# A change to a kernel

A Trainium2 kernel in Tile for eight cores. Each change is traced through the code before it is run; then its result is given, and at the end why.

## The inputs

From the reference program:

~~~python
kernel_name = 'mk_adaln_d1_jaxref_r8_cdbb3a'
~~~

The reference program's inputs, by name, type and shape, before any split over the cores:

~~~text
L0_attn_x: bfloat16 [4, 512, 256]
L0_attn_wq: bfloat16 [256, 256]
L0_attn_bq: bfloat16 [256]
L0_attn_wk: bfloat16 [256, 256]
L0_attn_bk: bfloat16 [256]
L0_attn_wv: bfloat16 [256, 256]
L0_attn_bv: bfloat16 [256]
L0_attn_wg: bfloat16 [256, 256]
L0_attn_bg: bfloat16 [256]
L0_attn_wo: bfloat16 [256, 256]
L0_attn_bo: bfloat16 [256]
L0_attn_gn_w: bfloat16 [256]
L0_attn_gn_b: bfloat16 [256]
L0_attn_gamma: bfloat16 [16]
L0_ffn_gate_kernel: bfloat16 [256, 8]
L0_ffn_w0_kernel: bfloat16 [8, 256, 512]
L0_ffn_w1_kernel: bfloat16 [8, 256, 512]
L0_ffn_wo_kernel: bfloat16 [8, 512, 256]
L0_c: bfloat16 [4, 256]
L0_wmod: bfloat16 [256, 1536]
~~~

## The kernel

This version passes the check below. Parts that the changes do not touch are left out, as marked.

~~~python
import concourse.bass as bass
import concourse.tile as tile
from concourse import mybir
from concourse.libnrt import (
    PhysicalAddress,
    get_dma_mask_from_physical,
    logical_to_physical_core_id,
)
F32 = mybir.dt.float32
BF = mybir.dt.bfloat16
I32 = mybir.dt.int32
U32 = mybir.dt.uint32
ALU = mybir.AluOpType
ACT = mybir.ActivationFunctionType
ENG = mybir.EngineType
EPS = 1e-5
C = 96
def input_shard_spec():
    b = ("core_a", "core_b")
    spec = {"L0_attn_x": (b, None, None), "L0_c": (b, None)}
    for n in ("wq", "wk", "wv", "wg"):
        spec["L0_attn_" + n] = (None, "hbm")
    for n in ("bq", "bk", "bv", "bg", "gn_w", "gn_b", "gamma"):
        spec["L0_attn_" + n] = ("hbm",)
    return spec
def kernel(tc, ins, outs):
    nc = tc.nc
    A = {k.replace("L0_", "").replace("attn_", "").replace("ffn_", "f_"): v[:] for k, v in ins.items()}
# ... lines 29 to 34 left out
    ):
        def wview(n):
            return A[n].rearrange("(k p) n -> p k n", p=128)
        g8 = cst.tile([8, 1], BF, name="g8")
        nc.gpsimd.dma_start(g8[:], A["gamma"].rearrange("(h o) -> h o", o=1), allow_slow_non_contiguous=True)
        ipar = cst.tile([128, 2], I32, name="ipar")
        nc.gpsimd.iota(ipar[:], pattern=[[0, 2]], base=0, channel_multiplier=1)
        GGr = act.tile([128, 2, 256], BF, name="GGr")
        abr = act.tile([128, 2], F32, name="abr")
        F = act.tile([128, 8, 512], BF, name="F")
        Fz = F[:].rearrange("p r n -> p (r n)").bitcast(U32)
        nc.gpsimd.memset(Fz[:], 0)
        early = cst.tile([1, 2], F32, name="early")
# ... lines 48 to 50 left out
        if True:
# ... lines 52 to 55 left out
            ):
                ps2cm = tc.psum_pool(name="ps2", bufs=1)
                ps2 = ps2cm.__enter__()
                cT = cst.tile([128, 2], BF, name="cT")
                nc.scalar.dma_start(cT[:], A["c"].rearrange("o (k p) -> p (o k)", p=128), allow_slow_non_contiguous=True)
                wmod = wts.tile([128, 2, 1536], BF, name="wmod")
                wmv = A["wmod"].rearrange("(k p) n -> p k n", p=128)
                nc.scalar.dma_start(wmod[:, :, 0:512], wmv[:, :, 0:512])
                xb = act.tile([128, 4, 256], BF, name="xb")
# ... lines 65 to 67 left out
                wqT = wts.tile([128, 2, 128], BF, name="wqT")
                wkv = wts.tile([128, 2, 256], BF, name="wkv")
                wgT = wts.tile([128, 2, 128], BF, name="wgT")
                nc.sync.dma_start(wkv[:, :, 0:128], wview("wk"))
                tz = cst.tile([8, 256], BF, name="tz")
                z8 = cst.tile([8, 128], F32, name="z8")
                td = nc.dram_tensor("tdecay", [8, 256], BF)
                D = cst.tile([128, 8, 128], BF, name="D")
# ... lines 76 to 78 left out
                zr = cst.tile([128, 128], F32, name="zr")
                brow = cst.tile([128, 256], BF, name="brow")
                ones = cst.tile([128, 128], BF, name="ones")
                cols = cst.tile([128, 6], BF, name="cols")
                colf = cst.tile([128, 6], F32, name="colf")
                gsrc = A["gamma"]
                def colload(eng, i, n):
                    eng.dma_start(cols[:, i:i + 1], A[n].rearrange("(p o) -> p o", o=1), allow_slow_non_contiguous=True)
                ident = cst.tile([128, 128], BF, name="ident")
                flip = cst.tile([128, 128], BF, name="flip")
                mhalf = cst.tile([128, 2], F32, name="mhalf")
                epsr = cst.tile([128, 1], F32, name="epsr")
                bob = cst.tile([128, 256], BF, name="bob")
                mpar = cst.tile([128, 2], F32, name="mpar")
# ... lines 93 to 102 left out
                st = act.tile([128, 4, 6], F32, name="st")
                mv = act.tile([128, 4, 2], F32, name="mv")
                rs = act.tile([128, 4], F32, name="rs")
                xn = act.tile([128, 4, 256], BF, name="xn")
                def lnstat(*ts):
                    for t in ts:
                        nc.vector.bn_stats(st[:, t, :], xb[:, t, :])
                    for t in ts:
                        nc.vector.bn_aggr(mv[:, t, :], st[:, t, :])
                def lnrstd(h):
                    ts = slice(2 * h, 2 * h + 2)
                    nc.vector.tensor_scalar(rs[:, ts], mv[:, ts, 1], EPS, None, ALU.add)
                    nc.gpsimd.tensor_tensor(rs[:, ts], rs[:, ts], mhalf[:], ALU.pow)
# ... lines 116 to 137 left out
                wo = wts.tile([128, 2, 256], BF, name="wo")
# ... lines 139 to 143 left out
                xo = act.tile([128, 2, 256], BF, name="xo")
                nc.sync.dma_start(xo[:], A["x"][0, bass.ds(hh * 256, 256), :].rearrange("(t p) d -> p t d", p=128))
                w0 = wts.tile([128, 8, 2, 512], BF, name="w0")
                w1 = wts.tile([128, 8, 2, 512], BF, name="w1")
                w2 = wts.tile([128, 8, 4, 256], BF, name="w2")
                gk = wts.tile([128, 2, 8], BF, name="gk")
                nc.sync.dma_start(bob[0:1, :], A["bo"].rearrange("(o n) -> o n", o=1))
                nc.sync.dma_start(gk[:], A["f_gate_kernel"].rearrange("(k p) n -> p k n", p=128))
                def wload(e):
                    nc.sync.dma_start(w0[:, e], A["f_w0_kernel"][e].rearrange("(k p) n -> p k n", p=128))
                    nc.sync.dma_start(w1[:, e], A["f_w1_kernel"][e].rearrange("(k p) n -> p k n", p=128))
                    nc.sync.dma_start(w2[:, e], A["f_wo_kernel"][e].rearrange("(k p) n -> p k n", p=128))
                for e in range(2):
                    wload(e)
                vb = act.tile([128, 4, 8 * 128 + 128], BF, name="vb")
                GG = act.tile([128, 2, 2, 256], BF, name="GG")
                ob = act.tile([128, 512], BF, name="ob")
                x1 = act.tile([128, 2, 256], F32, name="x1")
                x1h = act.tile([128, 2, 256], BF, name="x1h")
                x1l = act.tile([128, 2, 256], BF, name="x1l")
                sc = cst.tile([128, 2], BF, name="sc")
# ... lines 165 to 168 left out
                bd = cst.tile([128, 128], BF, name="bd")
                bda = cst.tile([128, 128], F32, name="bda")
                tri = cst.tile([128, 128], BF, name="tri")
                itc = cst.tile([128, C], BF, name="itc")
                it8 = cst.tile([128, 8], U32, name="it8")
                scb = cst.tile([128, 2, 128], BF, name="scb")
                modc = cst.tile([128, 8], F32, name="modc")
                def sel(t, v):
                    nc.gpsimd.memset(t[:], v)
                    tv = t[:].rearrange("p (a b) -> p a b", b=16)
                    nc.gpsimd.affine_select(out=tv, in_=tv, pattern=[[-16, 8], [0, 16]], compare_op=ALU.is_ge,
                                            fill=0.0, base=0, channel_multiplier=1)
                    nc.gpsimd.affine_select(out=tv, in_=tv, pattern=[[16, 8], [0, 16]], compare_op=ALU.is_ge,
                                            fill=0.0, base=15, channel_multiplier=-1)
                def vdiag(c):
                    return vb[:, c, 0:8 * 144].rearrange("p (h x) -> p h x", x=144)[:, :, 0:16]
                dk8 = D[:, :, 127]
                Dq = cst.tile([128, 128], F32, name="Dq")
                g128 = Dq[:, 127:128]
                bqe = cst.tile([128, 2], F32, name="bqe")
                hT = act.tile([128, 2, 512], BF, name="hT")
                qeo = act.tile([128, 2, 512], BF, name="qeo")
                qd = act.tile([128, 512], BF, name="qd")
                kT = act.tile([128, 512], BF, name="kT")
                kd = act.tile([128, 3, 128], BF, name="kd")
                sb_ = act.tile([128, 3, 128], BF, name="sb_")
                st2 = act.tile([128, 4, 6], F32, name="st2")
                gab = act.tile([128, 512], F32, name="gab")
                gsg = act.tile([128, 512], F32, name="gsg")
                wos = wts.tile([128, 2, 256], BF, name="wos")
                bog = act.tile([128, 256], BF, name="bog")
                pr = ps1.tile([128, 512], F32, name="pr")
                prs = [pr[:, 128 * c:128 * c + 128] for c in range(3)]
                am = [act.tile([128, 8, 128], BF, name="am%d" % c) for c in range(4)]
                s3 = [act.tile([128, 512], BF, name="s3%d" % c) for c in range(4)]
                hs_ = [slice(0, 256), slice(256, 512)]
                def warm(n):
                    for i in range(n):
                        nc.tensor.matmul(pr[:, 0:256].rearrange("p (a n) -> p a n", a=2), ones[:],
                                         ones[:].unsqueeze(1).to_broadcast([128, 2, 128]), start=True, stop=True)
                def modcols(j0, offs):
                    pm = pp.tile([128, 4], F32, name="pm%d" % j0, tag="pp")
                    for j, off in enumerate(offs):
                        for k in range(2):
                            nc.tensor.matmul(pm[:, j:j + 1], wmod[:, k, off:off + 128], sc[:, k:k + 1],
                                             start=(k == 0), stop=(k == 1))
                    return pm
                def modcols_evac(j0, pm):
                    nc.vector.tensor_copy(modc[:, j0:j0 + 2], pm[:, 0:2])
                    nc.vector.tensor_scalar_add(modc[:, j0 + 2:j0 + 4], pm[:, 2:4], 1.0)
                def norm(h):
                    for u in (2 * h, 2 * h + 1):
                        nc.vector.tensor_scalar(xn[:, u, :], xb[:, u, :], mv[:, u, 0:1], rs[:, u:u + 1], ALU.subtract, ALU.mult)
                def transp(h):
                    pt = [pp.tile([128, 256], F32, name="pt%d%d" % (h, k), tag="pp") for k in range(2)]
                    for k in range(2):
                        for t in range(2):
                            nc.tensor.matmul(pt[k][:, t * 128:(t + 1) * 128], xn[:, 2 * h + t, k * 128:(k + 1) * 128], flip[:], start=True, stop=True)
                    nc.scalar.activation(hT[:, 0, hs_[h]], pt[0][:], ACT.Identity, bias=modc[:, 0:1], scale=modc[:, 2:3])
                    nc.vector.tensor_scalar(hT[:, 1, hs_[h]], pt[1][:], modc[:, 3:4], modc[:, 1:2], ALU.mult, ALU.add)
                def rev(a):
                    return bass.AP(a.tensor, a.offset + 127, [list(a.ap[0]), [128, 2], [-1, 128]])
                def projk(h):
                    pk = pp.tile([128, 256], F32, name="pk%d" % h, tag="pp")
                    for k in range(2):
                        nc.tensor.matmul(pk[:], wkv[:, k, 0:128], hT[:, k, hs_[h]], start=(k == 0), stop=(k == 1))
                    nc.vector.tensor_scalar(kT[:, hs_[h]], pk[:], colf[:, 1:2], None, ALU.add)
                def projq(h):
                    pq = pp.tile([128, 256], F32, name="pq%d" % h, tag="pp")
                    for k in range(2):
                        nc.tensor.matmul(pq[:].rearrange("p (c n) -> p c n", c=2), wqT[:, k, :], rev(hT[:, k, hs_[h]]), start=(k == 0), stop=(k == 1))
                    return pq
                def qmask(h, par, pq):
                    if h and par:
                        nc.vector.tensor_scalar(qeo[:, par, hs_[h]], pq[:], mpar[:, par:par + 1], bqe[:, par:par + 1], ALU.mult, ALU.add)
                    else:
                        nc.scalar.activation(qeo[:, par, hs_[h]], pq[:], ACT.Identity, bias=bqe[:, par:par + 1], scale=mpar[:, par:par + 1])
                def qdec(h, pq):
                    n0 = 1 - h
                    nc.vector.scalar_tensor_tensor(qd[:, h * 256 + n0 * 128:h * 256 + 256].rearrange("p (c n) -> p c n", n=128),
                                                   pq[:, n0 * 128:256].rearrange("p (c n) -> p c n", n=128),
                                                   colf[:, 0:1], Dq[:].unsqueeze(1).to_broadcast([128, 2 - n0, 128]), ALU.add, ALU.mult)
                def projkv(c):
                    pkv = pp.tile([128, 256], F32, name="pkv%d" % c, tag="pp")
                    o = 0 if c < 3 else 128
                    for k in range(2):
                        nc.tensor.matmul(pkv[:, o:256], hT[:, k, c * 128:(c + 1) * 128], wkv[:, k, o:256], start=(k == 0), stop=False)
                    nc.tensor.matmul(pkv[:, o:256], ones[:], brow[:, o:256], start=False, stop=True)
                    if c < 3:
                        nc.vector.tensor_tensor(kd[:, c, :].rearrange("p (h x) -> p h x", x=16), pkv[:, 0:128].rearrange("p (h x) -> p h x", x=16),
                                                dk8.unsqueeze(2).to_broadcast([128, 8, 16]), ALU.mult)
                    nc.scalar.activation(vdiag(c), pkv[:, 128:256].rearrange("p (h x) -> p h x", x=16), ACT.Copy)
                def projg(h):
                    pg = pp.tile([128, 256], F32, name="pg%d" % h, tag="pp")
                    for k in range(2):
                        nc.tensor.matmul(pg[:].rearrange("p (c n) -> p c n", c=2), wgT[:, k, :], rev(hT[:, k, hs_[h]]), start=(k == 0), stop=(k == 1))
                    nc.scalar.activation(GG[:, h, 1, :], pg[:], ACT.Silu, bias=colf[:, 3:4])
                def state(c):
                    pu = pp.tile([128, 128], F32, name="pu%d" % c, tag="pp")
                    nc.tensor.matmul(pu[:], kd[:, c, :], vdiag(c), start=True, stop=True)
                    if c == 0:
                        nc.vector.tensor_tensor(sb_[:, 0, :], pu[:], bd[:], ALU.mult)
                    else:
                        um = rot.tile([128, 128], F32, name="um")
                        nc.vector.tensor_tensor(um[:], pu[:], bd[:], ALU.mult)
                        nc.vector.scalar_tensor_tensor(sb_[:, c, :], sb_[:, c - 1, :], g128, um[:], ALU.mult, ALU.add)
                def scores(c):
                    cs = slice(c * 128, (c + 1) * 128)
                    pA = ps2.tile([128, 2, 512], F32, name="psA%d" % c, tag="sA")
                    pB = ps2.tile([128, 2, 512], F32, name="psB%d" % c, tag="sB")
                    for i in range(4):
                        r = slice(32 * i, 32 * i + 32)
                        nc.tensor.matmul((pA, pB)[i // 2][:, i % 2, 0:256].rearrange("p (a n) -> p a n", a=2), kT[r, cs], qeo[r, :, cs], start=True, stop=True,
                                         tile_position=(32 * i, 0))
                    return pA, pB
                def maskA(c, pA):
                    nc.vector.tensor_tensor(am[c][:, 0:4, :].rearrange("p (i a) n -> p i (a n)", a=2), pA[:, :, 0:256],
                                            D[:, 0:4, :].rearrange("p (i a) n -> p i (a n)", a=2), ALU.mult)
                def maskB(c, pB, h0=4):
                    b = (h0 - 4) // 2
                    nc.scalar.activation(s3[c][:, b * 256:].rearrange("p (i m) -> p i m", i=2 - b), pB[:, b:2, 0:256], ACT.Copy)
                    nc.gpsimd.tensor_tensor(am[c][:, h0:8, :].rearrange("p a n -> p (a n)"), s3[c][:, b * 256:], D[:, h0:8, :].rearrange("p a n -> p (a n)"), ALU.mult)
                def retn(c):
                    cs = slice(c * 128, (c + 1) * 128)
                    pr = prs[c]
                    if c:
                        nc.tensor.matmul(pr, sb_[:, c - 1, :], qd[:, cs], start=True, stop=False)
                    for h in range(8):
                        nc.tensor.matmul(pr, vb[:, c, h * 128:(h + 1) * 128], am[c][:, h, :], start=(c == 0 and h == 0), stop=(h == 7))
                    nc.vector.bn_stats(st2[:, c, :], pr)
                def sqmean(a, b):
                    s3v = st2[:, a:b, :].rearrange("p c (h s) -> p (c h) s", s=3)
                    nc.vector.scalar_tensor_tensor(s3v[:, :, 0], s3v[:, :, 1], 64.0, s3v[:, :, 1], ALU.mult, ALU.mult)
                    if a == 0:
                        nc.vector.tensor_scalar(st2[:, 0, 0:1], st2[:, 0, 0:1], 512.0 * EPS, None, ALU.add)
                def gprod(a, b):
                    h = a // 2
                    g = slice(a % 2 * 128, a % 2 * 128 + (b - a) * 128)
                    src = prs[3] if a == 3 else pr[:, a * 128:b * 128]
                    nc.vector.tensor_tensor(GG[:, h, 0, g], src, GG[:, h, 1, g], ALU.mult)
                def modrow(g):
                    gs = slice(g * 256, g * 256 + 256)
                    off = (512, 1280)[g]
                    pgm = pp.tile([128, 256], F32, name="pgm%d" % g, tag="pp")
                    for k in range(2):
                        nc.tensor.matmul(pgm[:], scb[:, k, :], wmod[:, k, off:off + 256], start=(k == 0), stop=(k == 1))
                    nc.scalar.activation(gab[:, gs], pgm[:], ACT.Abs, scale=2.0)
                    nc.scalar.activation(gsg[:, gs], pgm[:], ACT.Copy)
                def modrow_sign(g, part=None):
                    gs = slice(g * 256, g * 256 + 256)
                    if part != 1:
                        nc.vector.tensor_scalar(gsg[:, gs], gsg[:, gs], 0.0, 0.5, ALU.is_ge, ALU.subtract)
                    if part != 0:
                        nc.vector.scalar_tensor_tensor(gab[:, gs], gab[:, gs], 0.5, gsg[:, gs], ALU.max, ALU.mult)
# ... lines 323 to 383 left out
                pas = [ps3.tile([128, 256], F32, name="pa%d" % t)[:] for t in range(2)]
                pxt = [ps3.tile([128, 256], F32, name="pxt0")[:]]
                px1 = ps3.tile([128, 512], F32, name="pxt1")
# ... lines 387 to 400 left out
                pst = pp.tile([128, 24], F32, name="pst", tag="pp")
# ... lines 402 to 405 left out
                ab = act.tile([128, 4], F32, name="ab")
                gm = act.tile([128, 3], F32, name="gm")
# ... lines 408 to 420 left out
                def pair(dst, src, sem):
                    for arm in tc.SwitchCoreId([ENG.Pool]):
                        peer = arm.logical ^ 1
                        pp_ = logical_to_physical_core_id(peer, arm.node_id_4)
                        pa = PhysicalAddress.from_phys(pp_, node_id=arm.node_id_4)
                        mask = get_dma_mask_from_physical(arm.pa.phys, pp_)
                        cc.remote_dma(dst, src(peer % 2), remote_sem=sem, pid=pa.pnc, routing_id=pa.rid, dma_engine_mask=mask)
                        if sem is cc.sems[1]:
                            for sm, d in ((cc.sems[0], GGr), (sem, abr)):
                                cc.wait_inc(sm, bin(mask).count("1"), acquire=[d[:]])
                pair(GGr[:], lambda q: GG[:, q, :, :], cc.sems[0])
                gks = wts.tile([128, 2, 8], BF, name="gks")
                sbb = wts.tile([128, 2, 128], BF, name="sbb")
                rc = act.tile([128, 2, 8], F32, name="rc")
# ... lines 435 to 443 left out
                prc = pp.tile([128, 2, 8], F32, name="prc", tag="pp")
# ... lines 445 to 449 left out
                Gn = act.tile([128, 2, 256], BF, name="Gn")
                gb_ = act.tile([128, 2, 256], BF, name="gb")
                GGf = GG[:].rearrange("p h j n -> p (h j n)")
                def gnorm(i, raw, gate, v):
                    nc.vector.tensor_scalar(gb_[:, i, :], gate, v[:, 1:2], None, ALU.mult)
                    nc.vector.scalar_tensor_tensor(Gn[:, i, :], raw, v[:, 0:1], gb_[:, i, :], ALU.mult, ALU.add)
# ... lines 456 to 465 left out
                pl = pp.tile([128, 2, 8], F32, name="pl", tag="pp")
                st3 = act.tile([128, 2, 6], F32, name="st3")
                mv3 = act.tile([128, 2, 2], F32, name="mv3")
                rs3 = act.tile([128, 2], F32, name="rs3")
                nmr = act.tile([128, 2], F32, name="nmr")
                xn2 = act.tile([128, 2, 256], BF, name="xn2")
                x1T = act.tile([128, 2, 256], BF, name="x1T")
                lg = act.tile([128, 2, 8], F32, name="lg")
                mc = act.tile([128, 2, 8], F32, name="mc")
# ... lines 475 to 510 left out
                m8 = act.tile([128, 2, 8], F32, name="m8")
                i8 = act.tile([128, 2, 8], U32, name="i8")
# ... lines 513 to 516 left out
                eq = act.tile([128, 2, 2, 8], BF, name="eq")
                nc.vector.tensor_tensor(eq[:], it8[:].unsqueeze(1).unsqueeze(1).to_broadcast([128, 2, 2, 8]),
                                        i8[:, :, 0:2].unsqueeze(3).to_broadcast([128, 2, 2, 8]), ALU.is_equal)
                psr = pp.tile([128, 2, 8], F32, name="psr", tag="pp")
# ... lines 521 to 525 left out
                sel = act.tile([128, 2, 8], BF, name="sel")
                nc.vector.tensor_tensor(sel[:], eq[:, :, 0, :], eq[:, :, 1, :], ALU.add)
                warm(6)
                cnt = act.tile([128, 1], I32, name="cnt")
                xgm = act.tile([128, 1], F32, name="xgm")
                dm = act.tile([128, 2], F32, name="dm")
                nc.vector.tensor_tensor(dm[:], m8[:, :, 0], m8[:, :, 1], ALU.subtract)
                th = act.tile([128, 2], F32, name="th")
                nc.scalar.activation(th[:], dm[:], ACT.Tanh, scale=0.5)
                slot = act.tile([128, 2, 8], F32, name="slot")
                nc.vector.tensor_tensor(slot[:], psr[:], sel[:], ALU.mult)
                nc.vector.tensor_reduce(xgm[:], psr[:, 1, :], mybir.AxisListType.X, ALU.max)
                nc.vector.tensor_copy(cnt[:], xgm[:])
                ps3cm.__exit__(None, None, None)
            with (
                tc.psum_pool(name="pq", bufs=2) as pq,
                tc.manual_schedule(),
            ):
                h2T = act.tile([128, 2, 256], BF, name="h2T")
                SPLIT = {2: 0, 4: 3}
                CH = {0: 0, 1: 1, 3: 2, 5: 3, 6: 4, 7: 5}
                P = act.tile([128, 2, 6, 128], BF, name="P")
                Pw = act.tile([128, 2, 6, 128], BF, name="Pw")
                comb = act.tile([128, 2, 8], F32, name="comb")
                w12 = act.tile([128, 2, 2], F32, name="w12")
                eqw = act.tile([128, 2, 2, 8], F32, name="eqw")
                def pv(T, t, e):
                    if e in SPLIT:
                        return T[:, t, SPLIT[e]:SPLIT[e] + 3, C:128]
                    return T[:, t, CH[e], 0:C]
                def itv(e):
                    return itc[:].rearrange("p (a b) -> p a b", a=3) if e in SPLIT else itc[:]
                def pbuild(*es):
                    for e in es:
                        for t in range(2):
                            nc.vector.tensor_scalar(pv(P, t, e), itv(e), slot[:, t, e:e + 1], None, ALU.is_equal)
                def weights():
                    nc.vector.tensor_scalar(w12[:, :, 0], th[:], 0.5, 0.5, ALU.mult, ALU.add)
                    nc.vector.tensor_scalar(w12[:, :, 1], th[:], -0.5, 0.5, ALU.mult, ALU.add)
                    nc.vector.tensor_tensor(eqw[:].rearrange("p t j e -> p (t j) e"), eq[:].rearrange("p t j e -> p (t j) e"),
                                            w12[:].rearrange("p t j -> p (t j)").unsqueeze(2).to_broadcast([128, 4, 8]), ALU.mult)
                    nc.vector.tensor_tensor(comb[:], eqw[:, :, 0, :], eqw[:, :, 1, :], ALU.add)
                def pwbuild(*es):
                    for e in es:
                        for t in range(2):
                            nc.vector.tensor_scalar(pv(Pw, t, e), itv(e), slot[:, t, e:e + 1], comb[:, t, e:e + 1], ALU.is_equal, ALU.mult)
                xgT = act.tile([128, 2, 8, C], BF, name="xgT")
                PT = act.tile([128, 6, 256], BF, name="PT")
                po = [pq.tile([128, 256], F32, name="po%d" % t, tag="o") for t in range(2)]
                ysb = act.tile([128, 6, 256], BF, name="ysb")
                inters = {}
                def gath(*es):
                    a = es[0]
                    for k, tag in ((0, "a"), (1, "b")):
                        pg_ = pq.tile([128, len(es), C], F32, name="pg%d%d" % (a, k), tag=tag)
                        for i, e in enumerate(es):
                            o = pg_[:, i, :].rearrange("p (a b) -> p a b", a=3) if e in SPLIT else pg_[:, i, :]
                            for t in range(2):
                                nc.tensor.matmul(o, xn2[:, t, k * 128:(k + 1) * 128], pv(P, t, e), start=(t == 0), stop=(t == 1))
                        dst = xgT[:, k, a:a + len(es), :]
                        if k == 0:
                            nc.scalar.activation(dst, pg_[:], ACT.Identity, bias=modc[:, 4 + k:5 + k], scale=modc[:, 6 + k:7 + k])
                        else:
                            nc.vector.tensor_scalar(dst, pg_[:], modc[:, 6 + k:7 + k], modc[:, 4 + k:5 + k], ALU.mult, ALU.add)
                def resid():
                    for t in range(2):
                        nc.tensor.matmul(po[t][:], ident[:], x1h[:, t, :], start=True, stop=False)
                        nc.tensor.matmul(po[t][:], ident[:], x1l[:, t, :], start=False, stop=False)
                def ptr(g):
                    ptt = pq.tile([128, 3, 256], BF, name="ptt%d" % g, tag="y")
                    for j in range(3):
                        for t in range(2):
                            nc.tensor.transpose(ptt[:, j, t * 128:(t + 1) * 128], Pw[:, t, 3 * g + j, :], ident[:])
                    nc.scalar.activation(PT[:, 3 * g:3 * g + 3, :], ptt[:], ACT.Copy)
                def ffn(e):
                    p0 = pq.tile([128, 4, C], F32, name="p0%d" % e, tag="a")
                    p1 = pq.tile([128, 4, C], F32, name="p1%d" % e, tag="b")
                    for w, p in ((w0, p0), (w1, p1)):
                        for m in range(4):
                            for k in range(2):
                                nc.tensor.matmul(p[:, m, :], w[:, e, k, m * 128:(m + 1) * 128], xgT[:, k, e, :], start=(k == 0), stop=(k == 1))
                    s0 = rot.tile([128, 4, C], BF, name="s0%d" % e, tag="s0")
                    nc.scalar.activation(s0[:], p0[:], ACT.Silu)
                    inters[e] = rot.tile([128, 4, C], BF, name="in%d" % e, tag="inter")
                    nc.vector.tensor_tensor(inters[e][:], p1[:], s0[:], ALU.mult)
                def yout(e):
                    py = pq.tile([C, 256], F32, name="py%d" % e, tag="y")
                    for m in range(4):
                        nc.tensor.matmul(py[:], inters[e][:, m, :], w2[:, e, m, :], start=(m == 0), stop=(m == 3))
                    if e in SPLIT:
                        for c in range(3):
                            r = slice(32 * c, 32 * c + 32)
                            nc.vector.tensor_tensor(ysb[C:128, SPLIT[e] + c, :], py[r, :], gab[r, 256:512], ALU.mult)
                    else:
                        nc.vector.tensor_tensor(ysb[0:C, CH[e], :], py[:], gab[0:C, 256:512], ALU.mult)
                def cmb(t, *chs):
                    for c in chs:
                        nc.tensor.matmul(po[t][:], PT[:, c, t * 128:(t + 1) * 128], ysb[:, c, :], start=False, stop=(c == 5))
                R = 32
                def more():
                    P2 = act.tile([128, 2, 8, R], BF, name="P2")
                    Pw2 = act.tile([128, 2, 8, R], BF, name="Pw2")
                    xg2 = act.tile([128, 2, 8, R], BF, name="xg2")
                    it2 = act.tile([128, R], BF, name="it2")
                    nc.vector.tensor_scalar(it2[:], itc[:, 0:R], float(C), None, ALU.add)
                    for t in range(2):
                        for e in range(8):
                            nc.vector.tensor_scalar(P2[:, t, e, :], it2[:], slot[:, t, e:e + 1], None, ALU.is_equal)
                    for k, tag in ((0, "a"), (1, "b")):
                        pg_ = pq.tile([128, 8, R], F32, name="pgr%d" % k, tag=tag)
                        for t in range(2):
                            nc.tensor.matmul(pg_[:], xn2[:, t, k * 128:(k + 1) * 128], P2[:, t, :, :], start=(t == 0), stop=(t == 1))
                        nc.scalar.activation(xg2[:, k], pg_[:], ACT.Identity, bias=modc[:, 4 + k:5 + k], scale=modc[:, 6 + k:7 + k])
                    for t in range(2):
                        for e in range(8):
                            nc.vector.tensor_scalar(Pw2[:, t, e, :], it2[:], slot[:, t, e:e + 1], comb[:, t, e:e + 1], ALU.is_equal, ALU.mult)
                    for e in range(8):
                        p0 = pq.tile([128, 4, R], F32, name="rp0%d" % e, tag="a")
                        p1 = pq.tile([128, 4, R], F32, name="rp1%d" % e, tag="b")
                        for w, p in ((w0, p0), (w1, p1)):
                            for m in range(4):
                                for k in range(2):
                                    nc.tensor.matmul(p[:, m, :], w[:, e, k, m * 128:(m + 1) * 128], xg2[:, k, e, :], start=(k == 0), stop=(k == 1))
                        s0 = rot.tile([128, 4, R], BF, name="rs0%d" % e, tag="rs0")
                        nc.scalar.activation(s0[:], p0[:], ACT.Silu)
                        i2 = rot.tile([128, 4, R], BF, name="ri%d" % e, tag="ri")
                        nc.vector.tensor_tensor(i2[:], p1[:], s0[:], ALU.mult)
                        ptt = pq.tile([R, 256], BF, name="rpt%d" % e, tag="y")
                        for t in range(2):
                            nc.tensor.transpose(ptt[:, t * 128:(t + 1) * 128], Pw2[:, t, e, :], ident[:])
                        pts = rot.tile([R, 256], BF, name="rps%d" % e, tag="rps")
                        nc.scalar.activation(pts[:], ptt[:], ACT.Copy)
                        py = pq.tile([R, 256], F32, name="rpy%d" % e, tag="y")
                        for m in range(4):
                            nc.tensor.matmul(py[:], i2[:, m, :], w2[:, e, m, :], start=(m == 0), stop=(m == 3))
                        y2 = rot.tile([R, 256], BF, name="ry%d" % e, tag="ry")
                        nc.vector.tensor_tensor(y2[:], py[:], gab[0:R, 256:512], ALU.mult)
                        for t in range(2):
                            nc.tensor.matmul(po[t][:], pts[:, t * 128:(t + 1) * 128], y2[:], start=False, stop=False)
                def dense():
                    cov = act.tile([128, 2, 8], F32, name="cov")
                    nc.vector.tensor_scalar(cov[:], slot[:], float(C + R) + 0.5, None, ALU.is_ge)
                    nc.vector.tensor_tensor(cov[:], cov[:], comb[:], ALU.mult)
                    for t in range(2):
                        pt2 = pq.tile([128, 2, 128], BF, name="pt2%d" % t, tag="y")
                        for k in range(2):
                            nc.tensor.transpose(pt2[:, k, :], xn2[:, t, k * 128:(k + 1) * 128], ident[:])
                        for k in range(2):
                            nc.vector.tensor_scalar(h2T[:, k, t * 128:(t + 1) * 128], pt2[:, k, :], modc[:, 6 + k:7 + k], modc[:, 4 + k:5 + k], ALU.mult, ALU.add)
                    with tc.For_i(0, 8) as e:
                        inter = rot.tile([128, 4, 256], BF, name="fint", tag="fint")
                        for m in range(4):
                            p0 = pq.tile([128, 256], F32, name="fp0%d" % m, tag="a")
                            p1 = pq.tile([128, 256], F32, name="fp1%d" % m, tag="b")
                            for w, p in ((w0, p0), (w1, p1)):
                                for k in range(2):
                                    nc.tensor.matmul(p[:], w[:, bass.ds(e, 1), k, m * 128:(m + 1) * 128].rearrange("p o n -> p (o n)"), h2T[:, k, :],
                                                     start=(k == 0), stop=(k == 1))
                            s0 = rot.tile([128, 256], BF, name="fs0%d" % m, tag="fs0")
                            nc.scalar.activation(s0[:], p0[:], ACT.Silu)
                            nc.vector.tensor_tensor(inter[:, m, :], p1[:], s0[:], ALU.mult)
                        for t in range(2):
                            py = pq.tile([128, 256], F32, name="fpy%d" % t, tag="y")
                            for m in range(4):
                                nc.tensor.matmul(py[:], inter[:, m, t * 128:(t + 1) * 128], w2[:, bass.ds(e, 1), m, :].rearrange("p o n -> p (o n)"),
                                                 start=(m == 0), stop=(m == 3))
                            yg = rot.tile([128, 256], BF, name="fyg%d" % t, tag="fyg")
                            nc.vector.scalar_tensor_tensor(yg[:], py[:], cov[:, t, bass.ds(e, 1)], gab[:, 256:512], ALU.mult, ALU.mult)
                            nc.tensor.matmul(po[t][:], ident[:], yg[:], start=False, stop=False)
                def overflow():
                    with tc.If(nv > C, preferred_fallthrough_block=False):
                        more()
                        with tc.If(nv > C + R, preferred_fallthrough_block=False):
                            dense()
                pbuild(0)
                gath(0)
                pbuild(1)
                gath(1)
                resid()
                ffn(0)
                pbuild(2, 3)
                nv = nc.values_load(cnt[127:128, 0:1], min_val=0, max_val=256)
                gath(2, 3)
                weights()
                modrow_sign(1, 1)
                ffn(1)
                yout(0)
                pbuild(4, 5)
                gath(4, 5)
                ffn(2)
                yout(1)
                pwbuild(0, 1, 2, 3)
                pbuild(6, 7)
                ffn(3)
                yout(2)
                gath(6, 7)
                ptr(0)
                ffn(4)
                yout(3)
                cmb(0, 0, 1)
                pwbuild(4, 5, 6, 7)
                ffn(5)
                yout(4)
                cmb(0, 2)
                ptr(1)
                ffn(6)
                yout(5)
                ffn(7)
                yout(6)
                cmb(0, 3)
                yout(7)
                cmb(0, 4)
                overflow()
                cmb(0, 5)
                nc.scalar.activation(ob[:, 0:256], po[0][:], ACT.Copy)
                cmb(1, 0, 1, 2, 3, 4, 5)
                nc.scalar.activation(ob[:, 256:512], po[1][:], ACT.Copy)
# ... lines 743 to 746 left out
                def m_of(r):
                    return get_dma_mask_from_physical(logical_to_physical_core_id(root + r, arm.node_id_4),
                                                      logical_to_physical_core_id(root, arm.node_id_4))
# ... lines 750 to 764 left out
~~~

## The check

Each version is built for the chip and then run in the instruction-level simulator with its race detector on. The run must end, and the outputs must be finite and agree with the reference within bounds. A version can fail by a data race, a semaphore race, a deadlock, NaN or inf, wrong values, a read of memory that it has not written, or a refusal by the build. The simulator fills memory that was never written with NaN and refuses most reads of bytes that still belong to an earlier tile. Tile gives a tile its slot at its first write; tiles of one tag take their slots in the order in which the code first writes them, while other ready work may be reordered; a deadlock over slots is found when the kernel is built.

## Change 1, to the kernel above

~~~diff
--- before.py
+++ after.py
@@ -527,6 +527,7 @@
                 nc.vector.tensor_tensor(sel[:], eq[:, :, 0, :], eq[:, :, 1, :], ALU.add)
                 warm(6)
                 cnt = act.tile([128, 1], I32, name="cnt")
+                cnt8 = act.tile([128, 8], I32, name="cnt8")
                 xgm = act.tile([128, 1], F32, name="xgm")
                 dm = act.tile([128, 2], F32, name="dm")
                 nc.vector.tensor_tensor(dm[:], m8[:, :, 0], m8[:, :, 1], ALU.subtract)
@@ -534,16 +535,15 @@
                 nc.scalar.activation(th[:], dm[:], ACT.Tanh, scale=0.5)
                 slot = act.tile([128, 2, 8], F32, name="slot")
                 nc.vector.tensor_tensor(slot[:], psr[:], sel[:], ALU.mult)
-                nc.vector.tensor_reduce(xgm[:], psr[:, 1, :], mybir.AxisListType.X, ALU.max)
-                nc.vector.tensor_copy(cnt[:], xgm[:])
+                nc.scalar.activation(cnt8[:], psr[:, 1, :], ACT.Copy)
                 ps3cm.__exit__(None, None, None)
             with (
                 tc.psum_pool(name="pq", bufs=2) as pq,
                 tc.manual_schedule(),
             ):
                 h2T = act.tile([128, 2, 256], BF, name="h2T")
-                SPLIT = {2: 0, 4: 3}
-                CH = {0: 0, 1: 1, 3: 2, 5: 3, 6: 4, 7: 5}
+                SPLIT = {3: 0, 4: 3}
+                CH = {0: 0, 1: 1, 2: 2, 5: 3, 6: 4, 7: 5}
                 P = act.tile([128, 2, 6, 128], BF, name="P")
                 Pw = act.tile([128, 2, 6, 128], BF, name="Pw")
                 comb = act.tile([128, 2, 8], F32, name="comb")
@@ -559,16 +559,22 @@
                     for e in es:
                         for t in range(2):
                             nc.vector.tensor_scalar(pv(P, t, e), itv(e), slot[:, t, e:e + 1], None, ALU.is_equal)
+                def pbuild3(a, c):
+                    for t in range(2):
+                        nc.gpsimd.tensor_tensor(P[:, t, c:c + 3, 0:C], itc[:].unsqueeze(1).to_broadcast([128, 3, C]),
+                                                slot[:, t, a:a + 3].unsqueeze(2).to_broadcast([128, 3, C]), ALU.is_equal)
                 def weights():
                     nc.vector.tensor_scalar(w12[:, :, 0], th[:], 0.5, 0.5, ALU.mult, ALU.add)
                     nc.vector.tensor_scalar(w12[:, :, 1], th[:], -0.5, 0.5, ALU.mult, ALU.add)
                     nc.vector.tensor_tensor(eqw[:].rearrange("p t j e -> p (t j) e"), eq[:].rearrange("p t j e -> p (t j) e"),
                                             w12[:].rearrange("p t j -> p (t j)").unsqueeze(2).to_broadcast([128, 4, 8]), ALU.mult)
                     nc.vector.tensor_tensor(comb[:], eqw[:, :, 0, :], eqw[:, :, 1, :], ALU.add)
-                def pwbuild(*es):
-                    for e in es:
-                        for t in range(2):
-                            nc.vector.tensor_scalar(pv(Pw, t, e), itv(e), slot[:, t, e:e + 1], comb[:, t, e:e + 1], ALU.is_equal, ALU.mult)
+                def pwbuild(a, sp, c):
+                    for t in range(2):
+                        nc.gpsimd.tensor_tensor(Pw[:, t, c:c + 3, 0:C], P[:, t, c:c + 3, 0:C],
+                                                comb[:, t, a:a + 3].unsqueeze(2).to_broadcast([128, 3, C]), ALU.mult)
+                        nc.gpsimd.tensor_tensor(pv(Pw, t, sp), pv(P, t, sp),
+                                                comb[:, t, sp:sp + 1].unsqueeze(2).to_broadcast([128, 3, C // 3]), ALU.mult)
                 xgT = act.tile([128, 2, 8, C], BF, name="xgT")
                 PT = act.tile([128, 6, 256], BF, name="PT")
                 po = [pq.tile([128, 256], F32, name="po%d" % t, tag="o") for t in range(2)]
@@ -587,10 +593,9 @@
                             nc.scalar.activation(dst, pg_[:], ACT.Identity, bias=modc[:, 4 + k:5 + k], scale=modc[:, 6 + k:7 + k])
                         else:
                             nc.vector.tensor_scalar(dst, pg_[:], modc[:, 6 + k:7 + k], modc[:, 4 + k:5 + k], ALU.mult, ALU.add)
-                def resid():
+                def resid(part, start):
                     for t in range(2):
-                        nc.tensor.matmul(po[t][:], ident[:], x1h[:, t, :], start=True, stop=False)
-                        nc.tensor.matmul(po[t][:], ident[:], x1l[:, t, :], start=False, stop=False)
+                        nc.tensor.matmul(po[t][:], ident[:], part[:, t, :], start=start, stop=False)
                 def ptr(g):
                     ptt = pq.tile([128, 3, 256], BF, name="ptt%d" % g, tag="y")
                     for j in range(3):
@@ -621,112 +626,69 @@
                 def cmb(t, *chs):
                     for c in chs:
                         nc.tensor.matmul(po[t][:], PT[:, c, t * 128:(t + 1) * 128], ysb[:, c, :], start=False, stop=(c == 5))
-                R = 32
-                def more():
-                    P2 = act.tile([128, 2, 8, R], BF, name="P2")
-                    Pw2 = act.tile([128, 2, 8, R], BF, name="Pw2")
-                    xg2 = act.tile([128, 2, 8, R], BF, name="xg2")
-                    it2 = act.tile([128, R], BF, name="it2")
-                    nc.vector.tensor_scalar(it2[:], itc[:, 0:R], float(C), None, ALU.add)
-                    for t in range(2):
-                        for e in range(8):
-                            nc.vector.tensor_scalar(P2[:, t, e, :], it2[:], slot[:, t, e:e + 1], None, ALU.is_equal)
-                    for k, tag in ((0, "a"), (1, "b")):
-                        pg_ = pq.tile([128, 8, R], F32, name="pgr%d" % k, tag=tag)
-                        for t in range(2):
-                            nc.tensor.matmul(pg_[:], xn2[:, t, k * 128:(k + 1) * 128], P2[:, t, :, :], start=(t == 0), stop=(t == 1))
-                        nc.scalar.activation(xg2[:, k], pg_[:], ACT.Identity, bias=modc[:, 4 + k:5 + k], scale=modc[:, 6 + k:7 + k])
-                    for t in range(2):
-                        for e in range(8):
-                            nc.vector.tensor_scalar(Pw2[:, t, e, :], it2[:], slot[:, t, e:e + 1], comb[:, t, e:e + 1], ALU.is_equal, ALU.mult)
-                    for e in range(8):
-                        p0 = pq.tile([128, 4, R], F32, name="rp0%d" % e, tag="a")
-                        p1 = pq.tile([128, 4, R], F32, name="rp1%d" % e, tag="b")
-                        for w, p in ((w0, p0), (w1, p1)):
-                            for m in range(4):
-                                for k in range(2):
-                                    nc.tensor.matmul(p[:, m, :], w[:, e, k, m * 128:(m + 1) * 128], xg2[:, k, e, :], start=(k == 0), stop=(k == 1))
-                        s0 = rot.tile([128, 4, R], BF, name="rs0%d" % e, tag="rs0")
-                        nc.scalar.activation(s0[:], p0[:], ACT.Silu)
-                        i2 = rot.tile([128, 4, R], BF, name="ri%d" % e, tag="ri")
-                        nc.vector.tensor_tensor(i2[:], p1[:], s0[:], ALU.mult)
-                        ptt = pq.tile([R, 256], BF, name="rpt%d" % e, tag="y")
-                        for t in range(2):
-                            nc.tensor.transpose(ptt[:, t * 128:(t + 1) * 128], Pw2[:, t, e, :], ident[:])
-                        pts = rot.tile([R, 256], BF, name="rps%d" % e, tag="rps")
-                        nc.scalar.activation(pts[:], ptt[:], ACT.Copy)
-                        py = pq.tile([R, 256], F32, name="rpy%d" % e, tag="y")
-                        for m in range(4):
-                            nc.tensor.matmul(py[:], i2[:, m, :], w2[:, e, m, :], start=(m == 0), stop=(m == 3))
-                        y2 = rot.tile([R, 256], BF, name="ry%d" % e, tag="ry")
-                        nc.vector.tensor_tensor(y2[:], py[:], gab[0:R, 256:512], ALU.mult)
-                        for t in range(2):
-                            nc.tensor.matmul(po[t][:], pts[:, t * 128:(t + 1) * 128], y2[:], start=False, stop=False)
-                def dense():
-                    cov = act.tile([128, 2, 8], F32, name="cov")
-                    nc.vector.tensor_scalar(cov[:], slot[:], float(C + R) + 0.5, None, ALU.is_ge)
-                    nc.vector.tensor_tensor(cov[:], cov[:], comb[:], ALU.mult)
-                    for t in range(2):
-                        pt2 = pq.tile([128, 2, 128], BF, name="pt2%d" % t, tag="y")
-                        for k in range(2):
-                            nc.tensor.transpose(pt2[:, k, :], xn2[:, t, k * 128:(k + 1) * 128], ident[:])
-                        for k in range(2):
-                            nc.vector.tensor_scalar(h2T[:, k, t * 128:(t + 1) * 128], pt2[:, k, :], modc[:, 6 + k:7 + k], modc[:, 4 + k:5 + k], ALU.mult, ALU.add)
-                    with tc.For_i(0, 8) as e:
-                        inter = rot.tile([128, 4, 256], BF, name="fint", tag="fint")
-                        for m in range(4):
-                            p0 = pq.tile([128, 256], F32, name="fp0%d" % m, tag="a")
-                            p1 = pq.tile([128, 256], F32, name="fp1%d" % m, tag="b")
-                            for w, p in ((w0, p0), (w1, p1)):
-                                for k in range(2):
-                                    nc.tensor.matmul(p[:], w[:, bass.ds(e, 1), k, m * 128:(m + 1) * 128].rearrange("p o n -> p (o n)"), h2T[:, k, :],
-                                                     start=(k == 0), stop=(k == 1))
-                            s0 = rot.tile([128, 256], BF, name="fs0%d" % m, tag="fs0")
-                            nc.scalar.activation(s0[:], p0[:], ACT.Silu)
-                            nc.vector.tensor_tensor(inter[:, m, :], p1[:], s0[:], ALU.mult)
-                        for t in range(2):
-                            py = pq.tile([128, 256], F32, name="fpy%d" % t, tag="y")
-                            for m in range(4):
-                                nc.tensor.matmul(py[:], inter[:, m, t * 128:(t + 1) * 128], w2[:, bass.ds(e, 1), m, :].rearrange("p o n -> p (o n)"),
-                                                 start=(m == 0), stop=(m == 3))
-                            yg = rot.tile([128, 256], BF, name="fyg%d" % t, tag="fyg")
-                            nc.vector.scalar_tensor_tensor(yg[:], py[:], cov[:, t, bass.ds(e, 1)], gab[:, 256:512], ALU.mult, ALU.mult)
-                            nc.tensor.matmul(po[t][:], ident[:], yg[:], start=False, stop=False)
                 def overflow():
                     with tc.If(nv > C, preferred_fallthrough_block=False):
-                        more()
-                        with tc.If(nv > C + R, preferred_fallthrough_block=False):
-                            dense()
-                pbuild(0)
+                        cov = act.tile([128, 2, 8], F32, name="cov")
+                        nc.vector.tensor_scalar(cov[:], slot[:], float(C) + 0.5, None, ALU.is_ge)
+                        nc.vector.tensor_tensor(cov[:], cov[:], comb[:], ALU.mult)
+                        for t in range(2):
+                            pt2 = pq.tile([128, 2, 128], BF, name="pt2%d" % t, tag="y")
+                            for k in range(2):
+                                nc.tensor.transpose(pt2[:, k, :], xn2[:, t, k * 128:(k + 1) * 128], ident[:])
+                            for k in range(2):
+                                nc.vector.tensor_scalar(h2T[:, k, t * 128:(t + 1) * 128], pt2[:, k, :], modc[:, 6 + k:7 + k], modc[:, 4 + k:5 + k], ALU.mult, ALU.add)
+                        with tc.For_i(0, 8) as e:
+                            ne = nc.values_load(cnt8[127:128, bass.ds(e, 1)], min_val=0, max_val=256)
+                            with tc.If(ne > C):
+                                inter = rot.tile([128, 4, 256], BF, name="fint", tag="fint")
+                                for m in range(4):
+                                    p0 = pq.tile([128, 256], F32, name="fp0%d" % m, tag="a")
+                                    p1 = pq.tile([128, 256], F32, name="fp1%d" % m, tag="b")
+                                    for w, p in ((w0, p0), (w1, p1)):
+                                        for k in range(2):
+                                            nc.tensor.matmul(p[:], w[:, bass.ds(e, 1), k, m * 128:(m + 1) * 128].rearrange("p o n -> p (o n)"), h2T[:, k, :],
+                                                             start=(k == 0), stop=(k == 1))
+                                    s0 = rot.tile([128, 256], BF, name="fs0%d" % m, tag="fs0")
+                                    nc.scalar.activation(s0[:], p0[:], ACT.Silu)
+                                    nc.vector.tensor_tensor(inter[:, m, :], p1[:], s0[:], ALU.mult)
+                                for t in range(2):
+                                    py = pq.tile([128, 256], F32, name="fpy%d" % t, tag="y")
+                                    for m in range(4):
+                                        nc.tensor.matmul(py[:], inter[:, m, t * 128:(t + 1) * 128], w2[:, bass.ds(e, 1), m, :].rearrange("p o n -> p (o n)"),
+                                                         start=(m == 0), stop=(m == 3))
+                                    yg = rot.tile([128, 256], BF, name="fyg%d" % t, tag="fyg")
+                                    nc.vector.scalar_tensor_tensor(yg[:], py[:], cov[:, t, bass.ds(e, 1)], gab[:, 256:512], ALU.mult, ALU.mult)
+                                    nc.tensor.matmul(po[t][:], ident[:], yg[:], start=False, stop=False)
+                resid(x1h, True)
+                pbuild(0, 1)
                 gath(0)
-                pbuild(1)
                 gath(1)
-                resid()
+                pbuild3(5, 3)
+                pbuild(2, 3)
                 ffn(0)
-                pbuild(2, 3)
-                nv = nc.values_load(cnt[127:128, 0:1], min_val=0, max_val=256)
+                nc.vector.tensor_reduce(xgm[:], cnt8[:], mybir.AxisListType.X, ALU.max)
+                nc.vector.tensor_copy(cnt[:], xgm[:])
                 gath(2, 3)
                 weights()
+                ffn(1)
+                nv = nc.values_load(cnt[127:128, 0:1], min_val=0, max_val=256)
+                pbuild(4)
                 modrow_sign(1, 1)
-                ffn(1)
                 yout(0)
-                pbuild(4, 5)
                 gath(4, 5)
+                pwbuild(0, 3, 0)
                 ffn(2)
                 yout(1)
-                pwbuild(0, 1, 2, 3)
-                pbuild(6, 7)
                 ffn(3)
                 yout(2)
                 gath(6, 7)
+                pwbuild(5, 4, 3)
                 ptr(0)
                 ffn(4)
                 yout(3)
-                cmb(0, 0, 1)
-                pwbuild(4, 5, 6, 7)
                 ffn(5)
                 yout(4)
-                cmb(0, 2)
+                cmb(0, 0, 1, 2)
                 ptr(1)
                 ffn(6)
                 yout(5)
@@ -735,6 +697,7 @@
                 cmb(0, 3)
                 yout(7)
                 cmb(0, 4)
+                resid(x1l, False)
                 overflow()
                 cmb(0, 5)
                 nc.scalar.activation(ob[:, 0:256], po[0][:], ACT.Copy)
~~~

### Trace

1. The hunks, in order.
 - `cnt8` [128,8] I32 is added to `act` (32 bytes per partition).
 - `tensor_reduce` and `tensor_copy` into `xgm`/`cnt` leave the first block. ScalarE now copies `psr[:, 1, :]` (PSUM) to `cnt8`.
 - `SPLIT` becomes {3:0, 4:3}, and `CH` gives expert 2 chunk 2.
 - `pbuild3` is added: GpSimd writes three chunks of `P`, columns 0:96.
 - `pwbuild` moves to GpSimd as a product of `P` and `comb`.
 - `resid` is split in two: x1h with start, x1l without.
 - `more` is removed. The dense path starts at C and gains an inner `If` on `cnt8[127, e]`.
 - The schedule is reordered; tags "o", "a", "b", "y" remain.

2. Is `cnt8` legal and written before its reads? `nc.scalar.activation(cnt8[:], psr[:, 1, :], ACT.Copy)` reads F32 PSUM on ScalarE and writes 4-byte SBUF. The values are integer counts up to 256, so conversion is exact. `slot` reads the same PSUM tile on VectorE, and Tile orders two engines on one bank within one tensor. The later reduce reads all eight written columns into F32 `xgm` with max. No addition accumulates at low precision. Then `cnt` is copied, and only after `ffn(1)` does `values_load(cnt[127:128, 0:1])` read it. Writer precedes reader.

3. Does the chunk map cover every byte?
 - Chunks 0, 1, 2 columns 0:96 belong to experts 0, 1, 2. Columns 96:128 of those chunks belong to expert 3 in three groups of 32.
 - Chunks 3, 4, 5 columns 0:96 belong to experts 5, 6, 7. Columns 96:128 belong to expert 4.
 - Six experts of 96 plus two split ones of 3×32 fill 6×128 = 768 exactly.

 `pbuild3(5, 3)` gives chunk c+i the slot column 5+i, which agrees with `CH`.

4. Is `P` complete before each `gath`? `pbuild(0, 1)` precedes gath(0) and gath(1). `pbuild(2, 3)` precedes gath(2,3). Expert 5 comes from `pbuild3` and 4 from `pbuild(4)`, both ahead of gath(4,5). Experts 6 and 7 come from `pbuild3`. VectorE's expert 4 write covers columns 96:128 while GpSimd covers 0:96, so the bytes are disjoint; reads by TensorE wait on both through Tile.

5. Are the GpSimd operands legal? `P`, `itc`, `slot` and `comb` are all SBUF, so the Trainium skill's PSUM section, which bars GpSimd from PSUM, is respected.
 - In `pbuild3` output and both inputs are [128,3,96]. `itc.unsqueeze(1)` and `slot[...].unsqueeze(2)` broadcast with zero steps.
 - The second product of `pwbuild` has [128,3,32] on all three operands, since `comb[:, t, sp:sp+1].unsqueeze(2)` is [128,1,1] and C // 3 is 32.
 - BF16 and F32 inputs are mixed. The skill says the ordinary elementwise path there computes in fp32, so integers up to 96 compare exactly and 1.0 times `comb` rounds to BF16 once, as the removed fused form did.

6. Does GpSimd read what another core of that engine wrote in the preceding instruction? The skill's GPSIMD page warns that consecutive Pool instructions do not synchronise the eight cores. Every product reads the same partitions it writes, so each core reads its own 16 partitions; `comb` and the split columns of `P` come from VectorE, ordered by Tile.

7. `Pw` coverage: `pwbuild(0, 3, 0)` writes chunks 0–2, columns 0:96 for experts 0–2, then 96:128 for expert 3. `weights()` ran before, so `comb` exists. `pwbuild(5, 4, 3)` writes chunks 3–5 in full. `ptr(0)` and `ptr(1)` follow their builders. Each transpose reads a full 128 columns, all written.

8. `ysb` coverage at `cmb(0, 0, 1, 2)`: it follows yout(4), so yout(0), (1), (2) have filled rows 0:96 of chunks 0–2 and yout(3) rows 96:128. `cmb(0, 3)` follows yout(5) and yout(4). `cmb(0, 4)` follows yout(6), `cmb(0, 5)` follows yout(7). `gab` is finished by `modrow_sign(1, 1)`, which still precedes yout(0).

9. Does splitting `resid` break accumulation? First trip: `resid(x1h, True)` writes po[0] and po[1], 128×256 each, in two slots of tag "o", each its own bank. Bits are set over all the columns used. Cmb, x1l and dense products all have start=False and add. Nothing else starts a group in those banks. The last `cmb` for each t has stop on c == 5, after x1l.

10. Slots: "a"/"b" order is gath(0), gath(1), ffn(0), gath(2,3), ffn(1), gath(4,5), ffn(2), ffn(3), gath(6,7), ffn(4) to ffn(7). Each tile is evacuated before the second one after it needs the slot. "inter" alternates ffn(e+1), yout(e), so two are live. "y" is py0, py1, py2, ptt0, py3, py4, ptt1, py5, each read before reuse. No reader is placed behind a later writer.

11. The overflow path. With a largest count of 90 it is skipped and slots 1–96 suffice. With 110, `cov` keeps slots above 96.5 times `comb`; `h2T` is built for t = 0 and 1. Trips e = 0, 3, 7 load `cnt8[127, e]`, the inclusive total at the last row. An expert with 60 is skipped and its `cov` is zero, so nothing is lost. One with 110 adds its last 14 tokens. All its rotating tiles are written inside the branch before being read. Is a register-indexed `values_load` with an `If` inside `For_i` accepted? The shape is an ordinary one-element read with a single loop register, and `w` and `cov` already use `bass.ds(e, 1)`; acceptance by the builder stays the residual risk.

12. Space: 32 bytes are added while P2, Pw2, xg2, it2 and several `rot` tags go. No PSUM tag is added.

13. Weighing: no printed line leaves bytes unwritten, misorders a writer, or breaks a bank's bits. The riskiest new access is the `Pw` product reading `P` chunks built by two engines; `pbuild(4)` before `pwbuild(5, 4, 3)` closes it. Remaining doubt lies in mixed-dtype GpSimd compares and the nested dynamic branch. The forecast is a pass.

Verdict before the run: it passes the check (chance of passing: 76 in 100).

### Result

The version was refused by the build.

~~~text
AssertionError: tensor_tensor on nc.gpsimd: is_equal with in0 dt.bfloat16, in1 dt.float32 and out dt.bfloat16 has no Pool-engine datapath: with a floating-point out the Pool engine runs only pow, or add, subtract and mult on floating-point inputs (neuron-cc: NCC_IBIR766 "the Pool engine only supports pow/add/subtract/mult for float TensorTensor", or NCC_IXCG966 / NCC_IXCG083 when in0 is a 32- or 64-bit integer); use nc.vector.tensor_tensor
~~~

## Trying a fix

The message refuses a `tensor_tensor` on `nc.gpsimd` with `is_equal`, in0 bfloat16, in1 float32 and out bfloat16. With a floating-point out the Pool engine runs only pow, or add, subtract and mult on floating-point inputs. The added `pbuild3` issues exactly that: `itc` is BF, `slot` is F32, `P` is BF, and the operator is `ALU.is_equal`. The first call, `pbuild3(5, 3)`, meets it at t = 0. The two products of `pwbuild` are also on GpSimd, but they use `ALU.mult` on floating-point inputs, which the message allows. The repair can supply an engine that runs this compare as a `tensor_tensor`. VectorE already compares `itc` with `slot` in `pbuild`, so the grouped compare moves there, while the three-chunk form and the GpSimd products stay. No other printed GpSimd `tensor_tensor` compares.

~~~diff
--- before.py
+++ after.py
@@ -562,5 +562,5 @@
                 def pbuild3(a, c):
                     for t in range(2):
-                        nc.gpsimd.tensor_tensor(P[:, t, c:c + 3, 0:C], itc[:].unsqueeze(1).to_broadcast([128, 3, C]),
+                        nc.vector.tensor_tensor(P[:, t, c:c + 3, 0:C], itc[:].unsqueeze(1).to_broadcast([128, 3, C]),
                                                 slot[:, t, a:a + 3].unsqueeze(2).to_broadcast([128, 3, C]), ALU.is_equal)
                 def weights():
~~~

VectorE takes the compare with the same three [128, 3, 96] operands, all in SBUF and starting at partition 0, so the refused form is gone. `P` is still complete before `gath(4, 5)`, and no space is added. The GpSimd products fit the operators that the message allows. What the refusal may have hidden is the register-indexed `values_load` with an `If` inside `For_i`, and the int32 reduction of `cnt8`. Those risks are moderate, so a pass is likelier. Chance of passing: 77 in 100.

The patched version passed the check.

The run confirms that the refusal is gone and that the whole patched version, `pwbuild` on GpSimd included, passes; it was not run on a chip. It does not show that the overflow branch was entered. The patch cures the fault. It gives up one part of the change: the compare for experts 5, 6 and 7 no longer runs on Pool beside VectorE's work, but in VectorE's own queue.

## Why change 1 failed

The rule that decides the case comes from the message: a Pool `tensor_tensor` with a floating-point output has only a short list of operations, and a compare is not among them. SBUF operands, matching shapes and exact values in fp32 do not make up for that. Before the change, every compare of `itc` with `slot` was a `tensor_scalar` on `nc.vector`, so Pool was never asked for one.

On a chip. The build refuses this version, so no program exists and nothing reaches a chip.

The trace in hindsight. Step 5 went wrong. It asked whether the GpSimd operands are legal, checked memory and shapes, and closed the mixed inputs with the statement that the ordinary elementwise path computes in fp32. That speaks of precision; it does not say which ALU operations that path offers for a float output. The operation `ALU.is_equal` was never tested.

The printed code held a hint: its `nc.gpsimd.tensor_tensor` calls use `ALU.pow` and `ALU.mult`, while `is_equal` compares stand on `nc.vector`. A new pairing of engine, instruction and operation was visible, although the rule itself stands in the message. Step 13 named "mixed-dtype GpSimd compares" as a doubt yet ranked the `Pw` product as the riskiest access.

Step 10's orders for "a"/"b" and "y" agree with the schedule; its "y" list only stops short of py6 and py7, and it does not list the tiles of the overflow branch. Step 11's doubt over whether the builder accepts the nested branch is settled by the patched version, which keeps those lines; whether the check's inputs enter that branch is not shown.

To carry over. When elementwise work moves to `nc.gpsimd.tensor_tensor` with a floating-point output, check the ALU operation itself against pow, add, subtract and mult, the last three on floating-point inputs, besides memory, shape and dtype. A compare that is refused there can stay on `nc.vector`, as here.
